# A change to a kernel

A Trainium2 kernel in raw Bass. Each change is traced through the code before it is run; then its result is given, and at the end why.

## The inputs

From the reference program:

~~~python
kernel_name = 'mk_flamingo_gated_d1_seqx_r2_65f1e9'
~~~

The reference program's inputs, by name, type and shape:

~~~text
x: float32 [8, 512, 512]
ctx_1024: float32 [8, 512, 512]
g_xattn: float32 [1]
g_ffn: float32 [1]
L0_xattn_w_igate: float32 [4, 1536]
L0_xattn_b_igate: float32 [4]
L0_xattn_w_fgate: float32 [4, 1536]
L0_xattn_b_fgate: float32 [4]
L0_xattn_ln_weight: float32 [512]
L0_ffn_Wg: float32 [8, 512]
L0_ffn_W1: float32 [8, 512, 2048]
L0_ffn_b1: float32 [8, 2048]
L0_ffn_W2: float32 [8, 2048, 512]
L0_ffn_b2: float32 [8, 512]
~~~

## The kernel

This version passes the check below. Parts that the changes do not touch are left out, as marked.

~~~python
from contextlib import ExitStack
import concourse.bass as bass
from concourse import mybir
F32 = mybir.dt.float32
F32R = mybir.dt.float32r
I32 = mybir.dt.int32
ALU = mybir.AluOpType
ACT = mybir.ActivationFunctionType
AX = mybir.AxisListType
P = 128
B, S, D = 8, 512, 512
NH = 4
DH = D // NH
ST = S // P
KT = D // P
E = 8
HID = 2048
HT = HID // P
TOK = B * S
# ... lines 20 to 23 left out
RT = 2 * -(-CAP // (2 * HI))
CT = 3
NC = HI // CT
CW = CT * RT
assert HI == CT * NC and CW <= 512 and CAP <= HI * RT
PAD = P
NQ = TOPK * TT
LN_EPS = 1e-5
# ... lines 32 to 38 stand in the diff
ROUND = 1.5 * 2 ** 23
START = 3
class Chain:
    def __init__(self, engine, signal, turn=0, per_turn=0):
        self.engine, self.sem, self.turn, self.per_turn, self.n = engine, signal, turn, per_turn, 0
    def __call__(self, ins):
        self.n += 1
        ins.then_inc(self.sem, 1)
        self.engine.wait_ge(self.sem, self.turn * self.per_turn + self.n)
    def closed(self):
        assert self.n == self.per_turn, (self.sem, self.n)
def build(nc, x, ctx_in, g_xattn, g_ffn, w_ig, b_ig, w_fg, b_fg, ln_w, w_router, w1, b1, w2, b2, out):
# ... lines 51 to 57 stand in the diff
    with stack:
        def sb(name, shape, dt=F32, where=stack):
            return where.enter_context(nc.sbuf_tensor(name, shape, dt))
        def sem(name):
            return stack.enter_context(nc.semaphore(name))
        PS = stack.enter_context(nc.psum_tensor("PS", [P, 8, 512], F32))
        ident = sb("ident", [P, P])
# ... lines 65 to 67 left out
        a_mem = ExitStack()
        ones = sb("ones", [P, S], F32, a_mem)
# ... lines 70 to 79 left out
        base = sb("base", [P, NQ, E], F32, a_mem)
        rb = sb("rb", [P, 8, NQ], F32, a_mem)
        row_f = sb("row_f", [P, E * HI], F32, a_mem)
        b_mem = a_mem.enter_context(ExitStack())
        one_lo = sb("one_lo", [P, 2, QG, P], F32, b_mem)
        one_hi = sb("one_hi", [P, 2, QG, E * HI], F32, b_mem)
# ... lines 86 to 105 stand in the diff
        heads = [sb(f"heads{p}", [P, ST, NH, VW], F32, a_mem) for p in range(2)]
        x_back = sb("x_back", [P, ST, D], F32, a_mem)
        xn = sb("xn", [P, ST, D], F32, a_mem)
        xnT = sb("xnT", [P, KT, S], F32, a_mem)
        x_front = sb("x_front", [P, ST, D], F32, a_mem)
        qn = sb("qn", [P, ST, D], F32, a_mem)
        vs = [sb(f"vs{p}", [P, ST, NH, VW], F32, a_mem) for p in range(2)]
        setup_mem = a_mem.enter_context(ExitStack())
        wload = sb("wload", [GR, 3 * D], F32, setup_mem)
        rload = sb("rload", [E, D], F32, setup_mem)
        bload = sb("bload", [E * HT, P], F32, setup_mem)
        setup_mem.close()
# ... lines 118 to 124 stand in the diff
        h_raw = sb("h_raw", [P, 3, CW])
        h_hi = sb("h_hi", [P, 3, CW], F32R)
        h_lo = sb("h_lo", [P, 3, CW], F32R)
        y_out = sb("y_out", [P, CT, D])
# ... lines 129 to 137 left out
        const_in = sem("const_in")
# ... lines 139 to 142 left out
        v_setup = sem("v_setup")
# ... lines 144 to 147 left out
        seed_made = [sem(f"seed_made{k}") for k in range(3)]
        q_made = sem("q_made")
        front_turned = sem("front_turned")
        front_copied = sem("front_copied")
# ... lines 152 to 166 stand in the diff
        scores_made = sem("scores_made")
        scored = sem("scored")
        head_summed = sem("head_summed")
        head_copied = sem("head_copied")
# ... lines 171 to 210 left out
        weight_copied = sem("weight_copied")
        V, A, G, T = nc.vector, nc.scalar, nc.gpsimd, nc.tensor
        N_CONST = 9
# ... lines 214 to 220 stand in the diff
        SCORE_ORDER = [0, 1, 3, 2]
        MADE = [1, 3, 3, 4]
        READ = [-3, -1, -1, 0]
        NEEDED = [1, 2, 4, 4]
        score_ps = [PS[:, SCORE, 0:S], PS[:, SCORE + 1, 0:S - P], PS[:, SCORE + 2, 0:S - 2 * P],
                    PS[:, SCORE + 1, S - P:S]]
        def near(b, step):
            return (b[0], b[1] + step)
        def at(b, each, more):
            return b[0] * (2 * each) + (b[1] * each + more)
        def at_own(b, each, more):
            return b[0] * each + (b[1] // 2 * each + more)
        def number(b):
            return b[0] * 2 + b[1]
        EARLY, MIDDLE = range(0, HT // 2), range(HT // 2, HT - 4)
        LATE = range(HT - 4, HT)
        LAST_BATCH = (0, B - 1)
        def one_hot(out, width, which):
            return nc.vector.tensor_tensor(out, iota_p[:, 0:width].rearrange("p (o c) -> p o c", o=1).to_broadcast([P, QG, width]),
                                           which.rearrange("p (q o) -> p q o", o=1).to_broadcast([P, QG, width]), ALU.is_equal)
        def times_value(ops, g, a):
            value = rb[:, 6 + a, g * QG:(g + 1) * QG].rearrange("p (q o) -> p q o", o=1).to_broadcast([P, QG, E * HI])
            return ops.tensor_tensor(hi_vals[:, g % 2, :, a, :], one_hi[:, g % 2, :, :], value, ALU.mult)
        def there(b):
            return not isinstance(b[0], int) or 0 <= b[1] < B
        YB, HB, XB = 0, 3, 6
# ... lines 247 to 256 left out
        def wait_past(eng, signal, value):
            if not isinstance(value, int) or value > 0:
                eng.wait_ge(signal, value)
        def wait_apart(eng, signal, value):
            if isinstance(value, int):
                return wait_past(eng, signal, value)
            eng.wait_ge(signal, value)
            eng.sem_inc(passed, 1)
# ... lines 265 to 272 left out
        def raw_w1(j):
            return raw[:, (j // 2) % 2, 0:2 * D].rearrange("p (k c) -> p k c", k=KT)[:, :, (j % 2) * P:(j % 2 + 1) * P]
# ... lines 275 to 278 left out
        def _(sp):
            def load_front(b):
                wait_apart(sp, q_made, at(b, 4, 0))
                sp.dma_start(x_front[:, :, :], x_rows[number(b)]).then_inc(x_front_in, 16)
            def load_ctx(b):
                p = b[1] % 2
                wait_apart(sp, head_summed, at(b, 4, -4))
                for t in range(ST):
                    sp.dma_start(vs[p][:, t, :, 0:DH], ctx_rows[number(b), t]).then_inc(ctx_in_sb[p], 16)
# ... lines 288 to 301 stand in the diff
            def store_xn(b):
                wait_apart(sp, xn_made, at(b, 1, 1))
                sp.dma_start(xn_rows[number(b)], xn[:, :, :]).then_inc(xn_stored, 16)
            def slot(b):
                ahead, front, back = near(b, 2), near(b, 1), near(b, -1)
                if there(front):
                    load_ctx(front)
                if there(ahead):
                    load_front(ahead)
                if there(back):
# ... lines 312 to 326 stand in the diff
            sp.dma_start(tanh_f[:, :], g_ffn.partition_broadcast(P)).then_inc(const_in, 16)
            sp.dma_start(gvec[:, :], ln_w.partition_broadcast(P)).then_inc(const_in, 16)
            sp.dma_start(xn_dram[TOK:TOK + PAD, :], zeros[:, :]).then_inc(xn_stored, 16)
            sp.dma_start(out[TOK:TOK + PAD, :], zeros[:, :]).then_inc(x1_stored, 16)
            for b in range(-1, 2):
                slot((0, b))
            with sp.Fori(0, (B - 4) // 2) as i:
                slot((i, 2))
                slot((i, 3))
            for b in range(B - 2, B):
                slot((0, b))
            def load_weights(e, g, wait):
                if wait is not None:
                    wait_apart(sp, w_ready, wait)
                sp.dma_start(raw[:, g % 2, 0:2 * D].rearrange("p (k c) -> p k c", k=KT),
                             w1[e].rearrange("(k p) n -> p k n", p=P)[:, :, 2 * g * P:(2 * g + 2) * P]).then_inc(raw_in[g % 2], 16)
                sp.dma_start(raw[:, g % 2, 2 * D:4 * D].rearrange("p (j n) -> p j n", j=2),
# ... lines 344 to 350 left out
            def load_b2(e):
                wait_apart(sp, y_taken, START + e * HI)
                sp.dma_start(b2_row[:, :], b2[e].partition_broadcast(P)).then_inc(b2_in, 16)
            with sp.Fori(0, E - 1) as e:
# ... lines 355 to 358 left out
            sp.wait_ge(y_added, 16 * HI * E)
            sp.wait_ge(x1_stored, 16 * (B + 1))
            sp.wait_ge(xn_stored, 16 * (B + 1))
            sp.wait_ge(const_in, 16 * N_CONST)
        @block.gpsimd
# ... lines 364 to 370 stand in the diff
            G.affine_select(out=ident[:, :], in_=ones[:, 0:P], compare_op=ALU.is_equal, fill=0.0, base=0,
                            pattern=[[-1, P]], channel_multiplier=1).then_inc(pool_const, 1)
            for p in range(2):
# ... lines 374 to 380 stand in the diff
                   allow_small_or_imprecise_dtypes=True)
            G.iota(token[:, :].rearrange("p (k t) -> p k t", k=TOPK), pattern=[[0, TOPK], [P, TT]], base=-TOK,
                   channel_multiplier=1, allow_small_or_imprecise_dtypes=True)
            G.iota(pad_row[:, :], pattern=[[0, 1]], base=TOK, channel_multiplier=1,
                   allow_small_or_imprecise_dtypes=True).then_inc(pool_const, 1)
            def mask(b, h):
                wait_apart(pool, decay_made, at(b, 4, h + 1))
                diag = decay[h % 2][:, :, :].rearrange("p t s -> p (t s)")
                diag = bass.AP(diag.tensor, diag.offset, [list(diag.ap[0]), [S + P, ST], [1, P]])
                G.affine_select(out=diag, in_=diag, compare_op=ALU.is_ge, fill=0.0, base=0,
                                pattern=[[0, ST], [1, P]], channel_multiplier=-1).then_inc(decay_masked, 1)
            def slot(b):
                if there(b):
                    for h in range(NH):
# ... lines 395 to 397 left out
            with pool.Fori(0, (B - 4) // 2) as i:
                slot((i, 2))
                slot((i, 3))
            for b in range(B - 2, B):
                slot((0, b))
            def first_rests(tiles):
                for j in tiles:
                    pool.wait_ge(w_upper, j + 1)
                    G.tensor_tensor(w_lo[:, w_at(j), 0:D].rearrange("p (k c) -> p k c", k=KT), raw_w1(j),
                                    w_hi[:, w_at(j), 0:D].bitcast(F32).rearrange("p (k c) -> p k c", k=KT), ALU.subtract)
                    G.tensor_tensor(w_lo[:, w_at(j), D:2 * D], raw_w2(j), w_hi[:, w_at(j), D:2 * D].bitcast(F32), ALU.subtract)\
# ... lines 409 to 411 left out
            for g in range(NQ // QG):
                pool.wait_ge(one_hi_made, g + 1)
                times_value(G, g, 0).then_inc(rows_spread, 1)
            pool.wait_ge(table_made, 2)
            pool.wait_ge(xn_stored, 16 * (B + 1))
            pool.wait_ge(x1_stored, 16 * (B + 1))
            pool.wait_ge(const_in, 16 * N_CONST)
            def gather(rows, ring, free):
                if free is not None:
                    wait_apart(pool, rows_turned, free)
                G.indirect_dma_start(out=gathered[0:RT, ring, :], out_offset=None, in_=xn_dram[:, :],
                                     in_offset=bass.IndirectOffsetOnAxis(ap=rows[0:RT, :], axis=0)
                                     ).then_inc(row_in[ring], 16)
            def add_rows(e, u, ordered=True):
# ... lines 426 to 428 left out
                G.indirect_dma_start(out=out[:, :], out_offset=bass.IndirectOffsetOnAxis(ap=rows_add[u % CT][0:RT, :], axis=0),
                                     in_=y_out[0:RT, u % CT, :], in_offset=None, compute_op=ALU.add,
# ... lines 431 to 434 left out
            def expert(e, last):
# ... lines 436 to 438 left out
                G.tensor_copy(rows_turn[:, 0:turns], slot_row[:, bass.ds(e * HI + CT, turns)]).then_inc(turn_rows_copied, 1)
# ... lines 440 to 447 left out
                pool.sem_inc(rows_free, 1)
# ... lines 449 to 452 left out
        def _(pe):
            pe.wait_ge(const_in, 16 * N_CONST)
            pe.wait_ge(pool_const, 4)
            for k in range(3 * KT):
                T.transpose(PS[:, 0, k * GR:(k + 1) * GR], wload[:, k * P:(k + 1) * P], ident[0:GR, 0:GR])
            for k in range(KT):
                T.transpose(PS[:, 1, k * E:(k + 1) * E], rload[:, k * P:(k + 1) * P], ident[0:E, 0:E])
            T.transpose(PS[:, 2, 0:P], bload[:, :], ident[:, :]).then_inc(weights_turned, 1)
            pe.wait_ge(consts_ready, 1)
            def turn_front(b, pos):
# ... lines 463 to 465 left out
                elif t == 0:
                    pe.wait_ge(ctx_in_sb[p], at_own(b, 64, 64))
# ... lines 468 to 470 left out
                for k in range(KT):
                    rows = qn[:, t, k * P:(k + 1) * P] if pos < ST else vs[p][:, t, k, 0:DH]
                    ins = T.transpose(PS[:, TURN + pos % 2, k * P:(k + 1) * P], rows, ident[:, :])
                ins.then_inc(front_turned, 1)
# ... lines 475 to 493 stand in the diff
                    wait_past(pe, scored, at(b, 16, 4 * h + READ[place]))
                    T.matmul(score_ps[t], kT[p][:, h, t * P:(t + 1) * P], qT[p][:, h, t * P:S],
                             start=True, stop=True).then_inc(scores_made, 1)
            def outputs(b, h):
                p = b[1] % 2
                wait_past(pe, head_copied, at(b, 4, h))
                for s in range(ST):
                    pe.wait_ge(scored, at(b, 16, 4 * h + NEEDED[s]))
                    for t in range(s + 1):
                        ins = T.matmul(head_ps[:, s, 0:DH + 1], decay[h % 2][:, t, s * P:(s + 1) * P],
                                       vs[p][:, t, h, 0:DH + 1], start=(t == 0), stop=(t == s))
                ins.then_inc(head_summed, 1)
            def columns_before(b, more):
                return min(b[1] + more, B) if isinstance(b[0], int) else at(b, 1, more)
# ... lines 508 to 514 stand in the diff
                    ins = T.transpose(back_ps(t, spread)[:, k * P:(k + 1) * P], xn[:, t, k * P:(k + 1) * P], ident[:, :])
                ins.then_inc(back_turned, 1)
            def router_products(b):
                pe.wait_ge(back_copied, START + at(b, 4, 4))
                pe.wait_ge(front_copied, min(b[1] + 4, B) * 8 if isinstance(b[0], int) else at(b, 8, 32))
                pe.wait_ge(logits_copied, START + at(b, 1, 0))
                for k in range(KT):
                    ins = T.matmul(PS[0:E, TURN + 1, :], wrouter[:, k, :], xnT[:, k, :], start=(k == 0), stop=(k == KT - 1))
                ins.then_inc(router_summed, 1)
            def turn_logits(b):
                wait_apart(pe, router_copied, at(b, 1, 1))
                for t in range(ST):
                    ins = T.transpose(logit_ps[:, t, :], logit_rows[:, t * P:(t + 1) * P], ident[0:E, 0:E])
                ins.then_inc(logits_made, 1)
            def slot(b):
                front, last = near(b, 1), near(b, -2)
                def turns(kind, *positions):
                    for t in positions:
                        if kind == "q" and there(front):
                            turn_front(front, t)
                        if kind == "ctx" and there(front):
                            turn_front(front, ST + t)
                        if kind == "x1" and there(last):
# ... lines 538 to 550 left out
                if there(b):
                    outputs(b, 0)
                turns("ctx", 0, 1, 2, 3)
                if there(front):
# ... lines 555 to 561 stand in the diff
                    scores(b, 3)
                    outputs(b, 2)
# ... lines 564 to 570 stand in the diff
                    scores(front, 0)
            for b in range(-2, 2):
                slot((0, b))
            with pe.Fori(0, (B - 4) // 2) as i:
                slot((i, 2))
                slot((i, 3))
            for b in range(B - 2, B + 2):
# ... lines 578 to 580 left out
            T.matmul(PS[:, 0, :], upper[:, :], flat, start=True, stop=True)
            T.matmul(PS[:, 1, :], ones[:, 0:P], flat, start=True, stop=True).then_inc(ranks_made, 1)
            for q in range(NQ):
# ... lines 584 to 586 left out
                T.matmul(PS[:, 2, 0:2 * E * HI], one_lo[:, q // QG % 2, q % QG, :], hi_vals[:, q // QG % 2, q % QG, :, :].rearrange("p a h -> p (a h)"),
                         start=(q == 0), stop=(q == NQ - 1)).then_inc(onehot_used, 1)
            def turn_rows(t, bank, landed, copied):
# ... lines 590 to 592 left out
                for k in range(KT):
                    ins = T.transpose(PS[:, XB + bank, k * P:k * P + RT], gathered[0:RT, t, k * P:(k + 1) * P], ident[0:RT, 0:RT])
                ins.then_inc(rows_turned, 1)
# ... lines 596 to 598 left out
            def first_layer(e, n):
# ... lines 600 to 606 left out
                for k in range(KT):
                    for a, (w, v) in enumerate(((w_hi, x_hi), (w_hi, x_lo), (w_lo, x_hi))):
                        ins = T.matmul(PS[:, HB + n % 3, 0:CW], w[:, w_at(j), k * P:(k + 1) * P], v[:, c, k, :],
                                       start=(k == 0 and a == 0), stop=(k == KT - 1 and a == 2))
                ins.then_inc(h_summed, 1)
            def expert(e, last):
                def second_layer(n):
                    c, j = divmod(n, HT)
                    pe.wait_ge(h_split, e * STEPS + (n + 1))
                    for t in range(CT):
                        if j == 0:
                            pe.wait_ge(y_taken, START + e * HI + (CT * (c - 1) + t + 1))
                        for a, (h, w) in enumerate(((h_hi, w_hi), (h_hi, w_lo), (h_lo, w_hi))):
                            ins = T.matmul(PS[0:RT, YB + t, :], h[:, n % 3, t * RT:(t + 1) * RT], w[:, w_at(j), D:2 * D],
                                           start=(j == 0 and a == 0), stop=(j == HT - 1 and a == 2))
                        if j == HT - 1:
                            ins.then_inc(y_tile, 1)
                    if j < HT - 1:
                        ins.then_inc(y_step, 1)
# ... lines 626 to 637 left out
        def _(act):
            def seed(kind, b, chain):
                n = (ST, ST * NH, ST)[kind]
                act.wait_ge(var_made[kind], at(b, 1, 1))
                chain(A.activation(small[kind][:, 3, 0:n], small[kind][:, 2, 0:n], ACT.Ln))
                A.activation(small[kind][:, 3, 0:n], small[kind][:, 3, 0:n], ACT.Exp, scale=-0.5).then_inc(seed_made[kind], 1)
            def copy_front(b, pos):
                dst = (qT, kT)[pos // ST][b[1] % 2][:, :, (pos % ST) * P:(pos % ST + 1) * P]
                act.wait_ge(front_turned, at(b, 8, pos + 1))
                if pos == 0:
                    wait_past(act, head_summed, at(b, 4, -4))
                A.copy(dst, PS[:, TURN + pos % 2, :].rearrange("p (k c) -> p k c", k=KT)).then_inc(front_copied, 1)
            def softplus(b, chain):
# ... lines 651 to 669 stand in the diff
                A.copy(heads[b[1] % 2][:, :, h, 0:DH + 1], head_ps[:, :, 0:DH + 1]).then_inc(head_copied, 1)
            def copy_back(b, t, spread):
                act.wait_ge(back_turned, START + at(b, 4, t + 1))
                if t == 0:
                    act.wait_ge(logits_made, START + at(b, 1, 0))
                A.copy(xnT[:, :, t * P:(t + 1) * P], back_ps(t, spread).rearrange("p (k c) -> p k c", k=KT)).then_inc(back_copied, 1)
            def copy_router(b):
                act.wait_ge(router_summed, at(b, 1, 1))
                act.wait_ge(logits_made, START + at(b, 1, 0))
                A.copy(logit_rows[:, :], PS[0:E, TURN + 1, :]).then_inc(router_copied, 1)
            def slot(b, chain):
                ahead, front, back, last = near(b, 2), near(b, 1), near(b, -1), near(b, -2)
                def copies(kind, *positions):
                    for t in positions:
                        if kind == "q" and there(front):
                            copy_front(front, t)
                        if kind == "ctx" and there(front):
                            copy_front(front, ST + t)
                        if kind == "x1" and there(last):
# ... lines 689 to 697 left out
                    exponentials(b, 1)
                copies("x1", 2, 3)
                if there(b):
                    copy_head(b, 0)
# ... lines 702 to 708 stand in the diff
                    softplus(front, chain)
                if there(b):
                    copy_head(b, 1)
# ... lines 712 to 719 left out
                if there(front):
                    exponentials(front, 0)
            fixed = Chain(act, a_setup)
            A.preload_act_table_set("natural_log_exp_and_others")
            slot((0, -2), fixed)
            act.wait_ge(const_in, 16 * N_CONST)
            A.activation(tanh_x[:, :], tanh_x[:, :], ACT.Tanh)
            A.activation(tanh_f[:, :], tanh_f[:, :], ACT.Tanh).then_inc(tanh_made, 1)
            A.preload_act_table_set("natural_log_exp_and_others")
            for b in range(-1, 2):
                slot((0, b), fixed)
            with act.Fori(0, (B - 4) // 2) as i:
# ... lines 732 to 735 left out
            for b in range(B - 2, B):
                slot((0, b), fixed)
            def upper_x(c, t, bank, turned):
                act.wait_ge(rows_turned, turned)
                A.copy(x_hi[:, c, :, t * RT:(t + 1) * RT],
                       PS[:, XB + bank, :].rearrange("p (k c) -> p k c", k=KT)[:, :, 0:RT]).then_inc(x_upper, 1)
            def upper_w(j, raw_arrived, free=None):
# ... lines 743 to 747 left out
                A.copy(w_hi[:, w_at(j), 0:D].rearrange("p (k c) -> p k c", k=KT), raw_w1(j))
                A.copy(w_hi[:, w_at(j), D:2 * D], raw_w2(j)).then_inc(w_upper, 1)
# ... lines 750 to 752 left out
            act.wait_ge(head_summed, NH * B)
# ... lines 754 to 764 left out
            A.activation(prob[:, :, :], prob[:, :, :], ACT.Exp).then_inc(b_exp, 1)
            first_w(EARLY[6:])
            act.wait_ge(x1_stored, 16 * (B + 1))
            act.wait_ge(xn_stored, 16 * (B + 1))
            act.wait_ge(logits_copied, START + B)
# ... lines 770 to 774 left out
            def hidden(e, n):
                if n % STEPS == 0:
                    if n > 0:
                        act.wait_ge(h_upper, e * STEPS + n)
                    A.copy(b1_now[:, :], b1_all[:, bass.ds(e * HT + n // STEPS * HT, HT)]).then_inc(b1_copied, 1)
# ... lines 780 to 783 left out
                A.activation(h_raw[:, n % 3, :], PS[:, HB + n % 3, 0:CW], ACT.Gelu, bias=b1_now[:, n % HT:n % HT + 1])
                A.activation(h_hi[:, n % 3, :], PS[:, HB + n % 3, 0:CW], ACT.Gelu,
                             bias=b1_now[:, n % HT:n % HT + 1]).then_inc(h_upper, 1)
# ... lines 787 to 799 left out
            with act.Fori(0, E - 1) as e:
                expert(e, False)
            expert(E - 1, True)
# ... lines 803 to 809 stand in the diff
                chain(V.tensor_tensor(w, y, v, ALU.mult))
                chain(V.tensor_tensor(w, w, y, ALU.mult))
                chain(V.tensor_scalar(w, w, -0.5, 1.5, ALU.mult, ALU.add))
                chain(V.tensor_tensor(y, y, w, ALU.mult))
            def row_stats(kind, src, chain):
                for t in range(ST):
                    ins = V.bn_stats(stats[kind][:, t, :], src[:, t, :])
                chain(ins)
                dve.sem_inc(passed, 1)
                mv = small[kind][:, 0:2, 0:ST].rearrange("p a t -> p t a")
                for t in range(ST):
                    ins = V.bn_aggr(mv[:, t, :], stats[kind][:, t, :])
                chain(ins)
                V.tensor_scalar(small[kind][:, 2, 0:ST], small[kind][:, 1, 0:ST], LN_EPS, None, ALU.add).then_inc(var_made[kind], 1)
            def normalise(kind, t, dst, src):
                return V.tensor_scalar(dst[:, t, :], src[:, t, :], small[kind][:, 0, t:t + 1], small[kind][:, 3, t:t + 1],
                                       ALU.subtract, ALU.mult)
# ... lines 827 to 829 left out
            def front_norm(b, chain):
                newton(0, b, ST, chain)
                wait_past(dve, front_turned, at(b, 8, -4))
                for t in range(ST):
# ... lines 834 to 861 stand in the diff
                    dve.wait_ge(scores_made, at(b, 16, 4 * h + MADE[place]))
                    d = decay[h % 2][:, t, t * P:S]
                    V.scalar_tensor_tensor(d, score_ps[t], SCORE_SCALE, d, ALU.mult, ALU.mult).then_inc(scored, 1)
            NHT = ST * NH
            def head_plane(k):
                return small[1][:, k, :]
            def back_stats(b, chain):
                hs, st = heads[b[1] % 2], stats[1]
                dve.wait_ge(head_copied, at(b, 4, 4))
                for t in range(ST):
                    for h in range(NH):
                        ins = V.bn_stats(st[:, t * NH + h, :], hs[:, t, h, 0:DH])
                chain(ins)
                dve.wait_ge(expneg_made, at(b, 1, 1))
                sums = hs[:, :, :, DH]
                r = head_plane(5).rearrange("p (t h) -> p t h", t=ST)
                V.scalar_tensor_tensor(r, sums, -1.0, sums, ALU.mult, ALU.max)
                V.tensor_tensor(head_plane(6), st[:, :, 1], st[:, :, 4], ALU.add)
                V.tensor_tensor(head_plane(7), st[:, :, 1], st[:, :, 4], ALU.subtract)
                chain(V.tensor_tensor(head_plane(8), st[:, :, 2], st[:, :, 5], ALU.add))
                V.tensor_tensor(r, r, expneg[b[1] % 2][:, :, :], ALU.max)
                V.tensor_scalar(head_plane(6), head_plane(6), 0.5, None, ALU.mult)
                chain(V.scalar_tensor_tensor(head_plane(7), head_plane(7), 0.25, head_plane(7), ALU.mult, ALU.mult))
                V.tensor_scalar(head_plane(5), head_plane(5), NORM_EPS, None, ALU.add)
                chain(V.scalar_tensor_tensor(head_plane(7), head_plane(8), 1.0 / DH, head_plane(7), ALU.mult, ALU.add))
                chain(V.reciprocal(head_plane(5), head_plane(5)))
                chain(V.tensor_tensor(head_plane(7), head_plane(7), head_plane(5), ALU.mult))
                chain(V.tensor_tensor(head_plane(7), head_plane(7), head_plane(5), ALU.mult))
                V.tensor_scalar(head_plane(2), head_plane(7), LN_EPS, None, ALU.add).then_inc(var_made[1], 1)
            def back_norm(b, chain):
                hs = heads[b[1] % 2]
                newton(1, b, NHT, chain)
                chain(V.tensor_tensor(head_plane(9), head_plane(3), head_plane(5), ALU.mult))
                for t in range(ST):
                    for h in range(NH):
                        k = t * NH + h
                        ins = V.scalar_tensor_tensor(hs[:, t, h, 0:DH], hs[:, t, h, 0:DH], small[1][:, 6, k:k + 1],
                                                     gvec[:, h * DH:(h + 1) * DH], ALU.subtract, ALU.mult)
                chain(ins)
            def residual(b):
                hs = heads[b[1] % 2]
                dve.wait_ge(x_back_in, at(b, 16, 16))
                for t in range(ST):
                    for h in range(NH):
                        k = t * NH + h
                        mine = x_back[:, t, h * DH:(h + 1) * DH]
                        ins = V.scalar_tensor_tensor(mine, hs[:, t, h, 0:DH], small[1][:, 9, k:k + 1], mine, ALU.mult, ALU.add)
                ins.then_inc(x1_made, 1)
# ... lines 910 to 912 left out
            def second_norm(b, chain):
# ... lines 914 to 916 left out
                for t in range(ST):
                    ins = normalise(2, t, xn, x_back)
                ins.then_inc(xn_made, 1)
# ... lines 920 to 923 left out
            def slot(b, chain):
                ahead, front, back, last = near(b, 2), near(b, 1), near(b, -1), near(b, -2)
# ... lines 926 to 931 left out
                if there(b):
                    weigh(b, 1)
                if there(back):
# ... lines 935 to 953 stand in the diff
                    copy_logits(last)
            slot((0, -2), link)
            dve.wait_ge(weights_turned, 1)
            wt = PS[:, 0, 0:3 * KT * GR].rearrange("p (k g) -> p k g", g=GR)
            link(V.tensor_copy(wgate[:, :, :], wt[:, 0:2 * KT, :]))
            link(V.tensor_tensor(wgate[:, KT:2 * KT, :], wgate[:, KT:2 * KT, :], wt[:, 2 * KT:3 * KT, :], ALU.add))
            link(V.tensor_copy(wrouter[:, :, :], PS[:, 1, 0:KT * E].rearrange("p (k e) -> p k e", e=E)))
            link(V.tensor_copy(b1_all[:, :], PS[:, 2, 0:P]))
            dve.wait_ge(tanh_made, 1)
            link(V.tensor_scalar(gvec[:, :], gvec[:, :], 1.0, tanh_x[:, 0:1], ALU.add, ALU.mult))
            dve.sem_inc(consts_ready, 1)
# ... lines 965 to 967 left out
            with dve.Fori(0, (B - 4) // 2) as i:
                chain = Chain(dve, v_chain, i, 2 * V_SLOT)
# ... lines 970 to 972 left out
            for b in range(B - 2, B):
# ... lines 974 to 983 left out
            dve.wait_ge(logits_copied, START + B)
            def over_e(v, n):
                return v.rearrange("p (q o) -> p q o", o=1).to_broadcast([P, n, E])
            link(V.tensor_reduce(rb[:, 1, 0:TT], logits[:, :, :], AX.X, ALU.max))
            V.tensor_tensor(prob[:, :, :], logits[:, :, :], over_e(rb[:, 1, 0:TT], TT), ALU.subtract).then_inc(b_sub, 1)
            dve.wait_ge(b_exp, 1)
            link(V.tensor_reduce(rb[:, 1, 0:TT], prob[:, :, :], AX.X, ALU.add))
            link(V.reciprocal(rb[:, 1, 0:TT], rb[:, 1, 0:TT]))
            link(V.tensor_tensor(prob[:, :, :], prob[:, :, :], over_e(rb[:, 1, 0:TT], TT), ALU.mult))
            for k in range(TOPK):
# ... lines 994 to 997 left out
                link(V.tensor_tensor(work[:, q0:q1, :], work[:, q0:q1, :], first, ALU.mult))
                link(V.tensor_reduce(rb[:, 2, q0:q1], work[:, q0:q1, :], AX.X, ALU.max))
                link(V.tensor_tensor(chosen[:, q0:q1, :], first, over_e(rb[:, 2, q0:q1], TT), ALU.is_equal))
                if k == 0:
                    link(V.scalar_tensor_tensor(prob[:, :, :], chosen[:, q0:q1, :], -2.0, prob[:, :, :], ALU.mult, ALU.add))
            dve.sem_inc(choice_made, 1)
            dve.wait_ge(ranks_made, 1)
            link(V.tensor_copy(work[:, :, :], PS[:, 1, :].rearrange("p (q e) -> p q e", e=E)))
            for ex in range(E):
                ins = V.tensor_tensor_scan(base[:, :, ex], ones[:, 0:NQ], work[:, :, ex], 0.0, ALU.mult, ALU.add)
            link(ins)
            link(V.tensor_tensor(base[:, :, :], base[:, :, :], work[:, :, :], ALU.subtract))
            link(V.tensor_tensor(base[:, :, :], base[:, :, :], PS[:, 0, :].rearrange("p (q e) -> p q e", e=E), ALU.add))
            link(V.tensor_tensor(base[:, :, :], base[:, :, :], chosen[:, :, :], ALU.mult))
            link(V.tensor_reduce(rb[:, 3, :], base[:, :, :], AX.X, ALU.add))
# ... lines 1013 to 1032 left out
            V.tensor_copy(slot_weight[:, :], PS[:, 2, E * HI:2 * E * HI]).then_inc(table_made, 1)
# ... lines 1034 to 1040 left out
            def rest_of_x(c, t, bank, count):
                dve.wait_ge(x_upper, count)
                V.tensor_tensor(x_lo[:, c, :, t * RT:(t + 1) * RT], PS[:, XB + bank, :].rearrange("p (k c) -> p k c", k=KT)[:, :, 0:RT],
                                x_hi[:, c, :, t * RT:(t + 1) * RT].bitcast(F32), ALU.subtract).then_inc(x_ready, 1)
            dve.wait_ge(x1_stored, 16 * (B + 1))
            dve.wait_ge(xn_stored, 16 * (B + 1))
# ... lines 1047 to 1052 left out
            def expert(e, last):
# ... lines 1054 to 1056 left out
                def take(c):
                    for t in range(CT):
# ... lines 1059 to 1066 left out
                        V.tensor_tensor(y_out[0:RT, t, :], PS[0:RT, YB + t, :], b2_row[0:RT, :], ALU.add).then_inc(y_taken, 1)
                def weigh_rows(c):
                    for t in range(CT):
# ... lines 1070 to 1072 left out
                        V.tensor_scalar(y_out[0:RT, t, :], y_out[0:RT, t, :], weight_now[0:RT, u:u + 1], None,
                                        ALU.mult).then_inc(y_ready, 1)
# ... lines 1075 to 1113 left out
~~~

## The check

Each version is built for the chip and then run in the instruction-level simulator with its race detector on. The run must end, and the outputs must be finite and agree with the reference within bounds. A version can fail by a data race, a semaphore race, a deadlock, NaN or inf, wrong values, a read of memory that it has not written, or a refusal by the build. The simulator fills memory that was never written with NaN and refuses most reads of bytes that still belong to an earlier tile. The race detector takes semaphore waits and drains, with what follows from them, as order. Queue order serves between TensorE's matmuls and transposes, except in the row-tile case below; on another engine it does not order a compute instruction's write after an earlier compute instruction's read, whatever the distance. It also counts as data races, when nothing orders them, two engines on one PSUM bank and 32-partition quadrant, reads included; two matmuls from different row tiles of one tiling mode into one bank and quadrant; and two Pool instructions in which different Q7 cores both read or both write the same 16 partitions, the cores being counted from each operand's start partition. A wait on an engine's compute instruction covers its earlier compute instructions. Most reads of SBUF or PSUM bytes last written under another tensor's name are refused, padding included.

## Change 1, to the kernel above

~~~diff
--- before.py
+++ after.py
@@ -32,7 +32,7 @@
 NORM_EPS = 1e-6
 SCORE_SCALE = float(DH) ** -0.5
 VW = DH + 2
-GR = 36
+GR = 2 * NH
 DROPPED = 1000.0
 LOWEST = -3.0e38
 QG = 8
@@ -51,7 +51,7 @@
     x_rows = x.rearrange("b (t p) d -> b p t d", p=P)
     ctx_rows = ctx_in.rearrange("b (t p) (h c) -> b t p h c", p=P, h=NH)
     xn_dram = nc.dram_tensor("xn_rows", (TOK + PAD, D), F32, kind="Internal").ap()
-    negmax_dram = nc.dram_tensor("negmax_rows", (B, NH * S), F32, kind="Internal").ap()
+    maxima_dram = nc.dram_tensor("maxima_rows", (B, NH * S), F32, kind="Internal").ap()
     out_rows = out[0:TOK, :].rearrange("(b t p) d -> b p t d", b=B, p=P)
     xn_rows = xn_dram[0:TOK, :].rearrange("(b t p) d -> b p t d", b=B, p=P)
     stack = ExitStack()
@@ -86,20 +86,20 @@
         hi_vals = sb("hi_vals", [P, 2, QG, 2, E * HI], F32, b_mem)
         b_mem.close()
         zeros = sb("zeros", [P, D], F32, a_mem)
-        gate_bias = sb("gate_bias", [GR, 1], F32, a_mem)
+        gate_bias = sb("gate_bias", [P, GR], F32, a_mem)
+        not_after = sb("not_after", [P, P], F32, a_mem)
         tanh_x = sb("tanh_x", [P, 1], F32, a_mem)
         wrouter = sb("wrouter", [P, KT, E], F32, a_mem)
         wgate = sb("wgate", [P, 2 * KT, GR], F32, a_mem)
         gvec = sb("gvec", [P, D], F32, a_mem)
-        g_f = sb("g_f", [NH, S], F32, a_mem)
-        g_i = sb("g_i", [NH, S], F32, a_mem)
-        g_t = sb("g_t", [NH, S], F32, a_mem)
-        g_cum = sb("g_cum", [NH, S], F32, a_mem)
+        g_pre = sb("g_pre", [P, ST, GR], F32, a_mem)
+        g_t = sb("g_t", [P, ST, NH], F32, a_mem)
+        g_log = sb("g_log", [P, ST, NH], F32, a_mem)
+        g_cum = sb("g_cum", [P, ST, NH], F32, a_mem)
         g_max = sb("g_max", [NH, S], F32, a_mem)
-        g_rows = sb("g_rows", [GR, S], F32, a_mem)
-        g_neg = sb("g_neg", [NH, S], F32, a_mem)
         logit_rows = sb("logit_rows", [E, S], F32, a_mem)
-        cols = [sb(f"cols{p}", [P, ST, GR], F32, a_mem) for p in range(2)]
+        cols = [sb(f"cols{p}", [P, ST, NH], F32, a_mem) for p in range(2)]
+        top_log = [sb(f"top_log{p}", [P, ST, NH], F32, a_mem) for p in range(2)]
         expneg = [sb(f"expneg{p}", [P, ST, NH], F32, a_mem) for p in range(2)]
         stats = [sb(f"stats{k}", [P, (ST, ST * NH, ST)[k], 6], F32, a_mem) for k in range(3)]
         small = [sb(f"small{k}", [P, 10, ST * NH], F32, a_mem) for k in range(3)]
@@ -118,7 +118,7 @@
         qT = [sb(f"qT{p}", [P, KT, S], F32, a_mem) for p in range(2)]
         kT = [sb(f"kT{p}", [P, KT, S], F32, a_mem) for p in range(2)]
         decay = [sb(f"decay{p}", [P, ST, S], F32, a_mem) for p in range(2)]
-        negmax = [sb(f"negmax{p}", [P, NH, S], F32, a_mem) for p in range(2)]
+        maxima = [sb(f"maxima{p}", [P, NH, S], F32, a_mem) for p in range(2)]
         a_mem.close()
         x_hi = sb("x_hi", [P, NC, KT, CW], F32R)
         x_lo = sb("x_lo", [P, NC, KT, CW], F32R)
@@ -152,15 +152,17 @@
         back_turned = sem("back_turned")
         back_copied = sem("back_copied")
         gates_made = sem("gates_made")
-        gates_taken = sem("gates_taken")
         abs_made = sem("abs_made")
         softplus_made = sem("softplus_made")
-        negrow_made = sem("negrow_made")
-        negrow_out = sem("negrow_out")
-        negmax_in = [sem(f"negmax_in{p}") for p in range(2)]
-        gate_rows_made = sem("gate_rows_made")
+        logs_made = sem("logs_made")
+        sums_made = sem("sums_made")
+        rows_made = sem("rows_made")
+        max_made = sem("max_made")
+        max_out = sem("max_out")
+        max_turned = sem("max_turned")
+        top_made = sem("top_made")
+        maxima_in = [sem(f"maxima_in{p}") for p in range(2)]
         cols_made = sem("cols_made")
-        cols_copied = sem("cols_copied")
         expneg_made = sem("expneg_made")
         decay_made = sem("decay_made")
         decay_masked = sem("decay_masked")
@@ -214,7 +216,9 @@
         TURN, GATE, SCORE, HEAD = 0, 2, 3, 6
         places = PS[:, HEAD:HEAD + 2, :].rearrange("p b (s c) -> p (b s) c", s=2)
         head_ps = places[:, :, 0:VW]
-        cols_ps = PS[:, GATE, 0:ST * GR].rearrange("p (t g) -> p t g", t=ST)
+        gates_ps = PS[:, GATE, 0:ST * GR].rearrange("p (t g) -> p t g", t=ST)
+        sums_ps = PS[:, GATE, 32:32 + ST * NH].rearrange("p (t h) -> p t h", t=ST)
+        max_ps = PS[:, GATE, 64:64 + ST * NH].rearrange("p (t h) -> p t h", t=ST)
         logit_ps = PS[:, TURN + 1, 0:ST * E].rearrange("p (t e) -> p t e", t=ST)
         def back_ps(t, spread):
             return PS[:, (GATE, SCORE, SCORE + 1, SCORE + 2)[t] if spread else GATE, :]
@@ -288,14 +292,14 @@
             def load_back(b):
                 wait_apart(sp, x1_stored, at(b, 16, 16))
                 sp.dma_start(x_back[:, :, :], x_rows[number(b)]).then_inc(x_back_in, 16)
-            def spread_negmax(b):
+            def spread_maxima(b):
                 p = b[1] % 2
-                wait_apart(sp, negrow_made, at(b, 1, 1))
-                sp.dma_start(negmax_dram[number(b)].rearrange("(h s) -> h s", h=NH), g_neg[:, :]).then_inc(negrow_out, 16)
-                wait_apart(sp, negrow_out, at(b, 16, 16))
+                wait_apart(sp, max_made, at(b, 1, 1))
+                sp.dma_start(maxima_dram[number(b)].rearrange("(h s) -> h s", h=NH), g_max[:, :]).then_inc(max_out, 16)
+                wait_apart(sp, max_out, at(b, 16, 16))
                 wait_apart(sp, decay_made, at(b, 4, -4))
-                sp.dma_start(negmax[p][:, :, :].rearrange("q h s -> q (h s)"),
-                             negmax_dram[number(b)].partition_broadcast(P)).then_inc(negmax_in[p], 16)
+                sp.dma_start(maxima[p][:, :, :].rearrange("q h s -> q (h s)"),
+                             maxima_dram[number(b)].partition_broadcast(P)).then_inc(maxima_in[p], 16)
             def store_x1(b):
                 wait_apart(sp, x1_made, START + at(b, 1, 1))
                 sp.dma_start(out_rows[number(b)], x_back[:, :, :]).then_inc(x1_stored, 16)
@@ -312,15 +316,15 @@
                     load_back(back)
                     store_x1(back)
                 if there(front):
-                    spread_negmax(front)
+                    spread_maxima(front)
                 if there(back):
                     store_xn(back)
             slot((0, -2))
             sp.wait_ge(pool_const, 1)
             sp.dma_start(wload[0:NH, :], w_fg).then_inc(const_in, 16)
-            sp.dma_start(wload[32:32 + NH, :], w_ig).then_inc(const_in, 16)
-            sp.dma_start(gate_bias[0:NH, :], b_fg.rearrange("(h o) -> h o", o=1)).then_inc(const_in, 16)
-            sp.dma_start(gate_bias[32:32 + NH, :], b_ig.rearrange("(h o) -> h o", o=1)).then_inc(const_in, 16)
+            sp.dma_start(wload[NH:GR, :], w_ig).then_inc(const_in, 16)
+            sp.dma_start(gate_bias[:, 0:NH], b_fg.partition_broadcast(P)).then_inc(const_in, 16)
+            sp.dma_start(gate_bias[:, NH:GR], b_ig.partition_broadcast(P)).then_inc(const_in, 16)
             sp.dma_start(rload[:, :], w_router).then_inc(const_in, 16)
             sp.dma_start(bload[:, :], b1.rearrange("e (j p) -> (e j) p", p=P)).then_inc(const_in, 16)
             sp.dma_start(tanh_x[:, :], g_xattn.partition_broadcast(P)).then_inc(const_in, 16)
@@ -364,7 +368,6 @@
         def _(pool):
             for s in from_start:
                 pool.sem_inc(s, START)
-            G.memset(wload[:, :], 0.0)
             G.memset(zeros[:, :], 0.0).then_inc(pool_const, 1)
             G.memset(ones[:, :], 1.0).then_inc(pool_const, 1)
             pool.wait_ge(pool_const, 2)
@@ -374,7 +377,8 @@
                 G.memset(vs[p][:, :, :, DH:VW], 1.0)
             G.affine_select(out=upper[:, :], in_=ones[:, 0:P], compare_op=ALU.is_gt, fill=0.0, base=0,
                             pattern=[[1, P]], channel_multiplier=-1)
-            G.memset(g_rows[:, :], 0.0)
+            G.affine_select(out=not_after[:, :], in_=ones[:, 0:P], compare_op=ALU.is_ge, fill=0.0, base=0,
+                            pattern=[[1, P]], channel_multiplier=-1)
             G.iota(iota_e[:, :, :], pattern=[[0, NQ], [-1, E]], base=E, channel_multiplier=0,
                    allow_small_or_imprecise_dtypes=True)
             G.iota(iota_p[:, :], pattern=[[1, P]], base=0, channel_multiplier=0,
@@ -475,19 +479,31 @@
             def gate_products(b):
                 p = b[1] % 2
                 pe.wait_ge(front_copied, at(b, 8, 8))
-                wait_past(pe, gates_taken, at(b, 1, 0))
+                wait_past(pe, top_made, at(b, 1, 0))
                 if b[1] >= 2:
                     pe.wait_ge(back_copied, START + at(b, 4, -8))
-                for k in range(2 * KT):
-                    src = qT[p][:, k, :] if k < KT else kT[p][:, k - KT, :]
-                    ins = T.matmul(PS[0:GR, GATE, :], wgate[:, k, :], src, start=(k == 0), stop=(k == 2 * KT - 1))
+                for t in range(ST):
+                    for k in range(2 * KT):
+                        src = (qT[p] if k < KT else kT[p])[:, k % KT, t * P:(t + 1) * P]
+                        ins = T.matmul(gates_ps[:, t, :], src, wgate[:, k, :], start=(k == 0), stop=(k == 2 * KT - 1))
                 ins.then_inc(gates_made, 1)
-            def gate_columns(b):
-                wait_apart(pe, gate_rows_made, at(b, 1, 1))
-                wait_apart(pe, cols_copied, at(b, 1, 0))
-                for t in range(ST):
-                    ins = T.transpose(cols_ps[:, t, :], g_rows[:, t * P:(t + 1) * P], ident[0:GR, 0:GR])
-                ins.then_inc(cols_made, 1)
+            def gate_sums(b):
+                pe.wait_ge(logs_made, at(b, 1, 1))
+                T.matmul(sums_ps, not_after[:, :], g_log[:, :, :], start=True, stop=False)
+                for t in range(ST - 1):
+                    earlier = g_log[:, t:t + 1, :].to_broadcast([P, ST - 1 - t, NH])
+                    ins = T.matmul(sums_ps[:, t + 1:ST, :], ones[:, 0:P], earlier, start=False, stop=(t == ST - 2))
+                ins.then_inc(sums_made, 1)
+            def turn_gates(b):
+                pe.wait_ge(cols_made, at(b, 1, 1))
+                for t in range(ST):
+                    ins = T.transpose(PS[0:NH, GATE, t * P:(t + 1) * P], cols[b[1] % 2][:, t, :], ident[:, :])
+                ins.then_inc(rows_made, 1)
+            def turn_maxima(b):
+                wait_apart(pe, max_made, at(b, 1, 1))
+                for t in range(ST):
+                    ins = T.transpose(max_ps[:, t, :], g_max[:, t * P:(t + 1) * P], ident[0:NH, 0:NH])
+                ins.then_inc(max_turned, 1)
             def scores(b, h):
                 p = b[1] % 2
                 for place, t in enumerate(SCORE_ORDER):
@@ -508,7 +524,7 @@
             def turn_back(b, t, spread):
                 pe.wait_ge(xn_made, at(b, 1, 1))
                 if t == 0:
-                    pe.wait_ge(cols_copied, columns_before(b, 3))
+                    pe.wait_ge(top_made, columns_before(b, 3))
                 if t == 0 or not spread:
                     pe.wait_ge(back_copied, START + at(b, 4, t))
                 for k in range(KT):
@@ -555,7 +571,12 @@
                     gate_products(front)
                 if there(b):
                     scores(b, 2)
+                if there(front):
+                    gate_sums(front)
+                if there(b):
                     outputs(b, 1)
+                if there(front):
+                    turn_gates(front)
                 if there(last) and there(b):
                     router_products(last)
                 if there(b):
@@ -564,7 +585,7 @@
                 if there(last) and there(b):
                     turn_logits(last)
                 if there(front):
-                    gate_columns(front)
+                    turn_maxima(front)
                 if there(b):
                     outputs(b, 3)
                 if there(front):
@@ -651,19 +672,19 @@
                 act.wait_ge(abs_made, at(b, 1, 1))
                 chain(A.activation(g_t[:, :], g_t[:, :], ACT.Exp, scale=-1.0))
                 A.activation(g_t[:, :], g_t[:, :], ACT.Ln, bias=1.0).then_inc(softplus_made, 1)
-            def exp_negmax(b):
-                act.wait_ge(cols_copied, at(b, 1, 1))
+            def exp_top(b):
+                act.wait_ge(top_made, at(b, 1, 1))
                 wait_past(act, x1_made, START + at(b, 1, -1))
-                A.activation(expneg[b[1] % 2][:, :, :], cols[b[1] % 2][:, :, 32:32 + NH], ACT.Exp).then_inc(expneg_made, 1)
+                A.activation(expneg[b[1] % 2][:, :, :], top_log[b[1] % 2][:, :, :], ACT.Exp, scale=-1.0).then_inc(expneg_made, 1)
             def exponentials(b, h):
                 p = b[1] % 2
                 if h == 0:
-                    act.wait_ge(cols_copied, at(b, 1, 1))
-                    act.wait_ge(negmax_in[p], at_own(b, 16, 16))
+                    act.wait_ge(cols_made, at(b, 1, 1))
+                    act.wait_ge(maxima_in[p], at_own(b, 16, 16))
                 wait_past(act, head_summed, at(b, 4, h - 1))
                 for t in range(ST):
-                    ins = A.activation(decay[h % 2][:, t, t * P:S], negmax[p][:, h, t * P:S], ACT.Exp,
-                                       bias=cols[p][:, t, h:h + 1])
+                    ins = A.activation(decay[h % 2][:, t, t * P:S], maxima[p][:, h, t * P:S], ACT.Exp,
+                                       bias=cols[p][:, t, h:h + 1], scale=-1.0)
                 ins.then_inc(decay_made, 1)
             def copy_head(b, h):
                 act.wait_ge(head_summed, at(b, 4, h + 1))
@@ -702,7 +723,7 @@
                 copies("ctx", 0, 1, 2, 3)
                 if there(b):
                     exponentials(b, 2)
-                    exp_negmax(b)
+                    exp_top(b)
                 if there(ahead):
                     seed(0, ahead, chain)
                 if there(front):
@@ -803,7 +824,7 @@
         @block.vector
         def _(dve):
             link = Chain(dve, v_setup)
-            V_SLOT = 30
+            V_SLOT = 26
             def newton(kind, b, n, chain):
                 v, y, w = (small[kind][:, k, 0:n] for k in (2, 3, 4))
                 dve.wait_ge(seed_made[kind], at(b, 1, 1))
@@ -834,28 +855,28 @@
                     normalise(0, t, qn, x_front).then_inc(q_made, 1)
             def gates_first(b, chain):
                 dve.wait_ge(gates_made, at(b, 1, 1))
-                gates = PS[:, GATE, :]
-                V.tensor_scalar(g_f[:, :], gates[0:NH, :], gate_bias[0:NH, 0:1], None, ALU.add)
-                chain(V.tensor_scalar(g_i[:, :], gates[32:32 + NH, :], gate_bias[32:32 + NH, 0:1], None, ALU.add))
-                dve.sem_inc(gates_taken, 1)
-                V.scalar_tensor_tensor(g_t[:, :], g_f[:, :], -1.0, g_f[:, :], ALU.mult, ALU.max).then_inc(abs_made, 1)
-            def gates_second(b, chain):
+                bias = gate_bias[:, :].rearrange("p (o g) -> p o g", o=1).to_broadcast([P, ST, GR])
+                chain(V.tensor_tensor(g_pre[:, :, :], gates_ps, bias, ALU.add))
+                f = g_pre[:, :, 0:NH]
+                V.scalar_tensor_tensor(g_t[:, :, :], f, -1.0, f, ALU.mult, ALU.max).then_inc(abs_made, 1)
+            def gate_logs(b):
                 dve.wait_ge(softplus_made, at(b, 1, 1))
-                chain(V.scalar_tensor_tensor(g_f[:, :], g_f[:, :], 0.0, g_t[:, :], ALU.min, ALU.subtract))
-                chain(V.tensor_tensor_scan(g_cum[:, :], ones[0:NH, :], g_f[:, :], 0.0, ALU.mult, ALU.add))
-                chain(V.tensor_tensor(g_i[:, :], g_i[:, :], g_cum[:, :], ALU.subtract))
-                chain(V.tensor_tensor_scan(g_max[:, :], ones[0:NH, :], g_i[:, :], LOWEST, ALU.mult, ALU.max))
-                wait_past(dve, negrow_out, at(b, 16, 0))
-                wait_past(dve, cols_made, at(b, 1, 0))
-                V.tensor_scalar(g_neg[:, :], g_max[:, :], -1.0, None, ALU.mult).then_inc(negrow_made, 1)
-                V.tensor_copy(g_rows[0:NH, :], g_i[:, :])
-                V.scalar_tensor_tensor(g_rows[32:32 + NH, :], g_cum[:, :], -1.0, g_max[:, :], ALU.mult, ALU.subtract)\
-                    .then_inc(gate_rows_made, 1)
+                V.scalar_tensor_tensor(g_log[:, :, :], g_pre[:, :, 0:NH], 0.0, g_t[:, :, :], ALU.min, ALU.subtract)\
+                    .then_inc(logs_made, 1)
             def gate_columns(b):
+                dve.wait_ge(sums_made, at(b, 1, 1))
+                wait_past(dve, decay_made, at(b, 4, -4))
+                V.tensor_copy(g_cum[:, :, :], sums_ps)
+                V.tensor_tensor(cols[b[1] % 2][:, :, :], g_pre[:, :, NH:GR], sums_ps, ALU.subtract).then_inc(cols_made, 1)
+            def gate_maxima(b):
+                dve.wait_ge(rows_made, at(b, 1, 1))
+                wait_past(dve, max_out, at(b, 16, 0))
+                V.tensor_tensor_scan(g_max[:, :], ones[0:NH, :], PS[0:NH, GATE, :], LOWEST, ALU.mult, ALU.max).then_inc(max_made, 1)
+            def gate_tops(b):
+                dve.wait_ge(max_turned, at(b, 1, 1))
                 dve.wait_ge(cols_made, at(b, 1, 1))
-                wait_past(dve, decay_made, at(b, 4, -4))
                 wait_past(dve, expneg_made, at(b, 1, -1))
-                V.tensor_copy(cols[b[1] % 2][:, :, :], cols_ps).then_inc(cols_copied, 1)
+                V.tensor_tensor(top_log[b[1] % 2][:, :, :], g_cum[:, :, :], max_ps, ALU.add).then_inc(top_made, 1)
             def weigh(b, h):
                 dve.wait_ge(decay_masked, at(b, 4, h + 1))
                 for place, t in enumerate(SCORE_ORDER):
@@ -935,19 +956,24 @@
                     residual(back)
                 if there(ahead):
                     front_stats(ahead, chain)
+                if there(front):
+                    gates_first(front, chain)
+                if there(ahead):
                     front_norm(ahead, chain)
                 if there(front):
-                    gates_first(front, chain)
+                    gate_logs(front)
                 if there(b):
                     weigh(b, 2)
                 if there(front):
-                    gates_second(front, chain)
+                    gate_columns(front)
                 if there(back):
                     second_stats(back, chain)
+                if there(front):
+                    gate_maxima(front)
                 if there(b):
                     weigh(b, 3)
                 if there(front):
-                    gate_columns(front)
+                    gate_tops(front)
                 if there(back):
                     second_norm(back, chain)
                 if there(last):
~~~

### Trace

1. The diff, in order.
 - `GR` goes from 36 to 8. `negmax_dram` becomes `maxima_dram`.
 - `gate_bias` becomes [P, 8]. `not_after`, `g_pre`, `g_log` and `top_log` are new. `g_t`, `g_cum` and `cols` become token-major. `g_f`, `g_i`, `g_rows` and `g_neg` go.
 - `negmax` SBUF becomes `maxima`, same size.
 - Semaphores: `logs_made`, `sums_made`, `rows_made`, `max_made`, `max_out`, `max_turned`, `top_made` and `maxima_in` replace the old handshakes.
 - GATE bank views: gates columns 0:32, sums 32:48, max 64:80.
 - SP: the maxima round trip; the gate weights and bias load differently.
 - Pool: the memsets of `wload` and `g_rows` go, `not_after` comes.
 - PE: new `gate_products`, `gate_sums`, `turn_gates`, `turn_maxima`. The `turn_back` wait is renamed.
 - ACT: `exp_top`, and `exponentials` with scale -1.
 - DVE: `V_SLOT` 26, new gate functions, new slot order.

2. Is `wload` wholly written without its memset? It has 8 rows. `wload[0:NH]` and `wload[NH:GR]` cover 0:4 and 4:8. The transposes fill 12*8 = 96 columns of bank 0, matching `wt`. `gate_bias` columns 0:4 and 4:8 are broadcast to 128 partitions. The DMAs number two weights, two biases, `rload`, `bload`, `tanh_x`, `tanh_f` and `gvec`, nine in all, which equals `N_CONST`. DVE reads the bias after `gates_made`, and PE passed `const_in` before that. Closed.

3. `not_after` is made before the last `pool_const` increment. Zeros, ones, ident and the last iota give 4, and `pe.wait_ge(pool_const, 4)` covers it. It keeps entries where i - p >= 0. With `lhsT.T @ rhs`, row i sums p <= i, an inclusive prefix. The value is right.

4. Are the written bits right in `gate_products`? Each of the four t groups finishes its eight matmuls before the next `start=True`. The Trainium skill's PSUM page says such a start clears the bank's bits, not its data, so finished columns survive. In `gate_sums`, the first matmul writes 16 columns with bits set. Then t=0 adds to blocks 1..3, t=1 to 2..3, t=2 to 3, all `start=False`. Block 3 gets its prefix plus totals 0, 1 and 2. `stop` comes on a partial view, and that page says `last_mm` has no effect on hardware. The broadcast shapes [P,3,4], [P,2,4] and [P,1,4] match their outputs.

5. GATE bank exclusion for batch f, in turn:
 - PE gates. DVE reads them after `gates_made`.
 - `logs_made` follows that read, then PE writes sums.
 - DVE's `tensor_copy` and subtract both read sums, and `cols_made` on the second covers the first.
 - PE `turn_gates` waits `cols_made`, overwriting partitions 0:4.
 - The DVE scan waits `rows_made`.
 - `turn_maxima` waits `max_made`, and `gate_tops` waits `max_turned`.
 - The next `gate_products` waits `top_made` >= f+1.
 No two engines meet in the bank. With `turn_back`: in slot b, last = b-2 and the wait is for `top_made` >= b+1, the top of batch b, made in slot b-1. For slot 2, last=0, it is 3. `gate_products(front)` waits `back_copied` at START+4*front-8, which includes the fourth copy of last. At the tail, `columns_before` caps at 8. Closed.

6. Operand rules: `gates_ps` + bias, `g_pre` - `sums_ps`, and `g_cum` + `max_ps` have one PSUM input each. The scan takes `ones` from SBUF and one PSUM row set of 512. The transposes are [P,4] with the full ident, giving [4,P], and [4,128] with ident[0:4,0:4], giving [128,4]. All are fp32 and start at partition 0.

7. Same-engine hazards on DVE. Is the `g_pre` write to read ordered? `chain(...)` closes gates_first. In `gate_logs`, that chained wait and `softplus_made` precede the read. `g_cum` is read in `gate_tops` after `cols_made`. Rewriting `g_pre`, `g_t`, `g_log` and `g_cum` for f+1 comes after `gates_made`, whose PE side waited `top_made` of f; that covers all earlier DVE reads. PE's reads of `g_log` precede `sums_made`.

8. `cols[p]` is rewritten at f after `decay_made` >= 4f-4, which covers all exponentials of f-2. PE's reads of the older cols precede the `rows_made` that DVE waited on. `top_log[p]` waits `expneg_made` >= f-1, so batch f-2 was read. `g_max` is rewritten after `max_out` >= 16f and after the previous `max_turned`. `maxima[p]` waits `decay_made` >= 4f-4. Each DMA on `max_out` is awaited before the next, so no increments mix. For f=5 in the loop (i=1, b[1]=3), `at_own` gives 16+32=48, the third load of parity 1. That holds.

9. Does the new order deadlock? Slot b:
 - PE: `outputs(b,0)`, ctx turns, products(front), `scores(b,2)`, sums, `outputs(b,1)`, `turn_gates`, `scores(b,3)`, `outputs(b,2)`, `turn_maxima`, `outputs(b,3)`.
 - DVE: `weigh(b,1)`, front_stats(ahead), gates_first, front_norm(ahead), gate_logs, `weigh(b,2)`, gate_columns, gate_maxima, `weigh(b,3)`, gate_tops.
 - ACT: ctx copies, `exponentials(b,2)`, exp_top, seed(ahead), softplus(front).
 `gates_first` needs only products, which need ctx copies. The seed needs `var_made` from before. `front_norm` needs front's q turns, 8(b+2)-4, already issued. Softplus needs `abs_made`, already signalled. `weigh(b,2)` needs `scores(b,2)`, ahead of sums on PE. `turn_gates` needs gate_columns, after `weigh(b,2)`, which does not need `outputs(b,1)`. gate_maxima needs `turn_gates`, before `scores(b,3)`, and `weigh(b,3)` comes later. `turn_maxima` follows `outputs(b,2)`, fed by `weigh(b,2)`. gate_tops follows `weigh(b,3)`. `exp_top(b)` wants `top_made` b+1, from the preceding slot. No cycle.

10. Chain count: the old functions held 1 + 4 chains (first, then the four of `gates_second`); the new ones hold 1. 30 - 4 = 26 agrees with `V_SLOT`.

11. Mathematics. `g_log` = min(f,0) - ln(1+exp(-|f|)); cols = i - F. The decay argument is cols_j - max_s, the same as bias plus negated maximum before. expneg = exp(-(F+max)), as old row 32 gave. Rounding of sums moves from a scan to PE fp32, a small change.

12. SBUF: 18 KiB goes with the 512-column row buffers apart from `g_max`; additions are under 2 KiB. Left-out lines might name a removed object, and nothing printed suggests it.

13. Weighing: no fault survives. The riskiest new access is PE overwriting `sums_ps` partitions 0:4 in `turn_gates`, closed by `pe.wait_ge(cols_made, at(b, 1, 1))`. Residual risk lies in the partial `stop` and in rounding. The forecast is a pass.

Verdict before the run: it passes the check (chance of passing: 87 in 100).

### Result

The version passed the check. It also gave the right result on a Trainium2 chip.

## Why change 1 passed

A near version failed with a data race:

~~~text
PsumBankConflict: PSUM bank conflict (core 0): PE WRITE(PS) and the earlier DVE READ(PS) both use PSUM bank 2, partitions 0-31, and nothing orders them: the earlier instruction is DVE instruction #44 and engine PE is only synchronized with DVE instructions through #43.
Prior Instruction I-6367 : DVE TensorCopy out=[dt.float32@g_cum_set:[[16, 128], [1, 16]]] in=[dt.float32@PS_set+1056:[[4096, 128], [1, 16]]]  update:S[v_setup]++1
[cut]
~~~

From that version to this one:

~~~diff
--- before.py
+++ after.py
@@ -825,5 +825,5 @@
         def _(dve):
             link = Chain(dve, v_setup)
-            V_SLOT = 27
+            V_SLOT = 26
             def newton(kind, b, n, chain):
                 v, y, w = (small[kind][:, k, 0:n] for k in (2, 3, 4))
@@ -864,9 +864,9 @@
                 V.scalar_tensor_tensor(g_log[:, :, :], g_pre[:, :, 0:NH], 0.0, g_t[:, :, :], ALU.min, ALU.subtract)\
                     .then_inc(logs_made, 1)
-            def gate_columns(b, chain):
+            def gate_columns(b):
                 dve.wait_ge(sums_made, at(b, 1, 1))
                 wait_past(dve, decay_made, at(b, 4, -4))
+                V.tensor_copy(g_cum[:, :, :], sums_ps)
                 V.tensor_tensor(cols[b[1] % 2][:, :, :], g_pre[:, :, NH:GR], sums_ps, ALU.subtract).then_inc(cols_made, 1)
-                chain(V.tensor_copy(g_cum[:, :, :], sums_ps))
             def gate_maxima(b):
                 dve.wait_ge(rows_made, at(b, 1, 1))
@@ -875,4 +875,5 @@
             def gate_tops(b):
                 dve.wait_ge(max_turned, at(b, 1, 1))
+                dve.wait_ge(cols_made, at(b, 1, 1))
                 wait_past(dve, expneg_made, at(b, 1, -1))
                 V.tensor_tensor(top_log[b[1] % 2][:, :, :], g_cum[:, :, :], max_ps, ALU.add).then_inc(top_made, 1)
@@ -965,5 +966,5 @@
                     weigh(b, 2)
                 if there(front):
-                    gate_columns(front, chain)
+                    gate_columns(front)
                 if there(back):
                     second_stats(back, chain)
~~~

The easiest place to break is GATE, bank 2. `turn_gates` transposes into `PS[0:NH, GATE, t * P:(t + 1) * P]` over `sums_ps`, which DVE reads twice in `gate_columns`. In this version `V.tensor_copy(g_cum[:, :, :], sums_ps)` comes first and the subtract after it carries `.then_inc(cols_made, 1)`. By the check's rule, a wait on an engine's compute instruction covers its earlier compute instructions, so `pe.wait_ge(cols_made, at(b, 1, 1))` covers both reads.

The near version had the copy after the subtract, as `chain(V.tensor_copy(g_cum[:, :, :], sums_ps))`. Its message shows a DVE TensorCopy into `g_cum`, reading `PS_set+1056` (2 × 512 + 32, the start of `sums_ps`) and incrementing `v_setup`. It is #44, and PE is synchronized only through #43, likely the subtract with `cols_made`. The PE write is likely a transpose of `turn_gates`. The chain's wait is on DVE and holds nothing on PE.

With that chain gone, `dve.wait_ge(cols_made, at(b, 1, 1))` in `gate_tops` orders the write of `g_cum` before its read. One chain fewer also takes `V_SLOT` from 27 to 26.

The trace in hindsight. The forecast was right. Step 5 decided it: "`cols_made` on the second covers the first" is the order that the near version lacked, and step 13 named the same access. Step 7 closed the read of `g_cum`.

Step 12 is false at "18 KiB goes": `g_f`, `g_i`, `g_t`, `g_cum`, `g_rows` and `g_neg` are six rows of 2 KiB, 12 KiB in all. Step 1 is false at "`cols` become token-major": it was already [P, ST, GR], and only its width falls from 36 to 4.

Step 9 leaves the back-path work on DVE out of its order. Step 12 rested on left-out lines for removed names. The result settles that doubt, the partial `stop` in the simulator and on the chip, and the rounding doubt for the tested inputs.

To carry over. When a PSUM region is read by several DVE instructions and PE then overwrites its bank, check that the semaphore PE waits on is raised by the last of those reads, by a later compute instruction of DVE, or behind a DVE wait or drain that covers them; a DVE-side chain wait by itself does not hold PE.
